# A change to a kernel

A Trainium2 kernel in raw Bass. Each change is traced through the code before it is run; then its result is given, and at the end why.

## The inputs

From the reference program:

~~~python
kernel_name = 'mk_lm_tower_d2_tok_ids512_r4_522131'
~~~

The reference program's inputs, by name, type and shape:

~~~text
x: int32 [64, 256]
L0_tok_weight: float32 [8000, 128]
L0_attn_Wqkv: float32 [384, 128]
L0_attn_temperature: float32 [8, 1, 1]
L0_attn_Wproj: float32 [128, 128]
L0_attn_bproj: float32 [128]
L0_ffn_W_router: float32 [128, 32]
L0_ffn_b_router: float32 [32]
L0_ffn_W_up: float32 [8, 128, 341]
L0_ffn_b_up: float32 [8, 341]
L0_ffn_W_down: float32 [32, 341, 128]
L0_ffn_b_down: float32 [32, 128]
L1_attn_Wq: float32 [128, 1024]
L1_attn_Wk: float32 [128, 1024]
L1_attn_Wv: float32 [128, 1024]
L1_attn_Wo: float32 [1024, 128]
L1_attn_bo: float32 [128]
L1_ffn_gate_w: float32 [128, 8]
L1_ffn_gate_b: float32 [8]
L1_ffn_w1: float32 [8, 128, 256]
L1_ffn_b1: float32 [8, 256]
L1_ffn_w2: float32 [8, 256, 128]
L1_ffn_b2: float32 [8, 128]
~~~

## The kernel

This version passes the check below. Parts that the changes do not touch are left out, as marked.

~~~python
from contextlib import ExitStack
import concourse.bass as bass
from concourse import mybir
F32 = mybir.dt.float32
F16 = mybir.dt.float16
F32R = mybir.dt.float32r
BF16 = mybir.dt.bfloat16
U32 = mybir.dt.uint32
U16 = mybir.dt.uint16
I32 = mybir.dt.int32
ALU = mybir.AluOpType
ACT = mybir.ActivationFunctionType
AX = mybir.AxisListType
P = 128
C = 128
# ... lines 16 to 28 left out
H1 = 8
# ... lines 30 to 32 left out
PORTS = ((0, 14), (14, 22), (22, 27), (27, 30), (30, 31))
ND = PORTS[-1][1]
NKA = 3
NK = len(PORTS)
XR, WR, YR = 11, 8, 4
# ... lines 38 to 45 left out
RING = END0 + WR
# ... lines 47 to 64 left out
    def __init__(self, eng, sem, base=0):
        self.eng, self.sem, self.base, self.n = eng, sem, base, 0
# ... lines 67 to 71 left out
def lm_tower(nc, x, L0_tok_weight, L0_attn_Wqkv, L0_attn_temperature, L0_attn_Wproj, L0_attn_bproj,
# ... lines 73 to 75 left out
    with ExitStack() as ctx:
        def sb(name, shape, dt=F32):
            return ctx.enter_context(nc.sbuf_tensor(name, shape, dt))
        def sem(name):
            return ctx.enter_context(nc.semaphore(name))
        bank = [ctx.enter_context(nc.psum_tensor(f"bank{n}", [P, 512], F32)) for n in range(8)]
# ... lines 82 to 92 left out
        ident = sb("ident", [P, P])
# ... lines 94 to 148 left out
        before = sb("before", [P, P])
# ... lines 150 to 203 left out
        causal = sb("causal", [P, 3 * P])
        wT = sb("wT", [P, 3, C])
        wqk = sb("wqk", [P, H1, C])
        wvo = sb("wvo", [P, H1, C])
# ... lines 208 to 220 stand in the diff
        rinv = sb("rinv", [P, 4, 2])
        pr_flat = pr_place[:].rearrange("p k n -> p (k n)")
        pr = pr_flat[:, 0:15 * P].rearrange("p (k n) -> p k n", k=5)
        prT = pr_flat[:, 15 * P:21 * P].rearrange("p (k n) -> p k n", k=2)
# ... lines 225 to 288 left out
        with ExitStack() as early:
            def sbe(name, shape):
                return early.enter_context(nc.sbuf_tensor(name, shape, F32))
# ... lines 292 to 295 left out
        wqk_part = [sb(f"wqk_part{k}", [P, H1, C], F32R) for k in range(2)]
        wvo_part = [sb(f"wvo_part{k}", [P, H1, C], F32R) for k in range(2)]
        x_part = [sb(f"x_part{k}", [P, 2, 2 * P], F32R) for k in range(2)]
# ... lines 299 to 360 left out
        ac_ready = sem("ac_ready")
        dn_mm = sem("dn_mm")
# ... lines 363 to 370 stand in the diff
        fold_ready = sem("fold_ready")
        h2_in = [sem(f"h2_in{p}") for p in range(2)]
# ... lines 373 to 376 left out
        xT3_ready = sem("xT3_ready")
        part_ready = sem("part_ready")
# ... lines 379 to 384 stand in the diff
        max_ready = sem("max_ready")
        exp_ready = sem("exp_ready")
# ... lines 387 to 389 left out
        prT_mm = sem("prT_mm")
        prT_ready = sem("prT_ready")
        head_mm = sem("head_mm")
        h3_ready = sem("h3_ready")
# ... lines 394 to 400 stand in the diff
        def t_bank(u):
            return bank[6] if u < TWO_T and u % 2 else bank[5]
        def there(u, count=NB * H1):
            return not isinstance(u, int) or 0 <= u < count
        consts4 = sem("consts4")
# ... lines 406 to 409 left out
        xT4_ready = sem("xT4_ready")
        gate_mm = sem("gate_mm")
        lg4_ready = sem("lg4_ready")
# ... lines 413 to 445 left out
        def gated(i):
            return 0 <= i < NG
        STEPS, STEP_AT, STEP_END = place_steps()
        U = NB * H1
# ... lines 450 to 453 left out
        for t, u in SLOT_OF.items():
            early = u - 4 if t < RING + WR else max(u - 4 - min(3, (t - RING - WR + 2) // 2), (PORTS[portion_of(t)][1] + 1) * 2 * H1 + H1 + 1)
# ... lines 456 to 508 left out
        def _(sp):
# ... lines 510 to 550 left out
            sp.wait_ge(consts4, 10 + 3 * NK)
# ... lines 552 to 578 left out
            def make_bundle():
                sp.wait_ge(w_c, 16 * (12 + NK))
# ... lines 581 to 620 left out
            def load_end(t):
                k, q = portion_of(t), t - RING
                j = t - UNIT0[k]
                if q == 0:
                    sp.wait_ge(head_mm, U)
# ... lines 626 to 651 left out
            def store_h(n):
                sp.wait_ge(h3_ready, n + 1)
                sp.dma_start(h3buf_b[bass.ds(n, 1)].rearrange("a p j c -> (a p) j c"), h3[:, n % 2]).then_inc(h3_out[n % 2], 16)
# ... lines 655 to 685 left out
        def _(pool):
            pool.memset(ident[:], 0.0).then_inc(consts, 1)
# ... lines 688 to 741 left out
            pool.iota(whichi[:], pattern=[[1, E1]], base=0, channel_multiplier=0).then_inc(consts4, 1)
            pool.iota(desti[:], pattern=[[1, 2], [2 * P, TG]], base=0, channel_multiplier=2).then_inc(consts4, 1)
            pool.memset(padrow[:, 0:C + 1], 0.0).then_inc(consts4, 1)
            pool.memset(padrow[:, C + 1:XW].bitcast(U32), NOWHERE).then_inc(consts4, 1)
            for k in range(NK):
                pool.iota(row0[:, k], pattern=[[REGS[k], E1]], base=BASES[k], channel_multiplier=0).then_inc(consts4, 1)
                pool.iota(ui[:, k:k + 1], pattern=[[0, 1]], base=BASES[k], channel_multiplier=UT).then_inc(consts4, 1)
            pool.wait_ge(consts4, 4 + 2 * NK)
            pool.tensor_copy(which[:], whichi[:]).then_inc(consts4, 1)
            for k in range(NK):
                pool.tensor_copy(nextrow[:, k], row0[:, k]).then_inc(consts4, 1)
            pool.tensor_copy(row0f[:], row0[:]).then_inc(consts4, 1)
            pool.tensor_copy(dest[:], desti[:]).then_inc(consts4, 1)
            pool.tensor_copy(uf[:], ui[:]).then_inc(consts4, 1)
            pool.tensor_copy(onesb[:], ones[:]).then_inc(consts4, 1)
            pool.tensor_copy(beforeb[:], before[:]).then_inc(consts4, 1)
            pool.memset(causal[:], 0.0).then_inc(consts4, 1)
            pool.tensor_copy(identb[:], ident[:]).then_inc(consts4, 1)
            pool.wait_ge(consts4, 12 + 3 * NK)
            for k in (0, 2):
                pool.affine_select(out=causal[:, k * P:(k + 1) * P], in_=causal[:, k * P:(k + 1) * P], compare_op=ALU.is_ge,
                                   fill=-BIG, base=0, pattern=[[-1, P]], channel_multiplier=1).then_inc(consts4, 1)
# ... lines 764 to 831 left out
            def normalise(u, h):
                pool.wait_ge(rinv_ready, u + 1)
                pool.tensor_scalar(pr[:, u % PRN, 0:P], pr[:, u % PRN, 0:P], rinv[:, h % 4, 0:1], None, ALU.mult)
                pool.tensor_scalar(pr[:, u % PRN, P:3 * P], pr[:, u % PRN, P:3 * P], rinv[:, h % 4, 1:2], None, ALU.mult)\
                    .then_inc(pr_ready_pool, 1)
            def adding(u, later):
                for d in range(2):
                    if u - 2 - d in RESULT_AT and u - d < U:
                        add_rows(RESULT_AT[u - 2 - d], 2 * d + later)
                    if u - 4 - d in RESULT_AT and u - 2 - d < U:
                        add_residual(RESULT_AT[u - 4 - d], 2 * d + later)
            for u in range(NI * 2 * H1):
                n, h = u // H1, u % H1
                i, p = n // 2, n % 2
                if 0 <= u - N_LAG < POOL_NORM:
# ... lines 847 to 854 stand in the diff
                if u - 2 in STEP_AT and STEPS[STEP_AT[u - 2]][2] is not None:
                    give_unit(STEPS[STEP_AT[u - 2]][2])
                adding(u, 1)
            for q in range(YR):
                pool.wait_ge(z_out[q], given(UNIT0[NK], q))
        @block.scalar
        def _(act):
            act.wait_ge(consts, 7)
            act.wait_ge(prep_t, 1)
            act.activation(ids[:], bank[0][:, 0:P], ACT.Copy).then_inc(ids_ready, 1)
            act.wait_ge(prep_t, 5)
            act.activation(wqkvT[:], bank[1][:, 0:3 * C], ACT.Copy).then_inc(prep_c, 1)
            act.activation(wprojT[:], bank[2][:, 0:C], ACT.Copy).then_inc(prep_c, 1)
            act.wait_ge(prep_t, 7)
            act.activation(headc[:], bank[3][:, 0:H0], ACT.Copy).then_inc(prep_c, 1)
            act.activation(mtemp[:], bank[4][:, 0:P], ACT.Copy).then_inc(prep_c, 1)
            def normalise(dst, src, a):
                for j in range(TG):
                    ins = act.activation(dst[:, j, 0:C], src[:, j], ACT.Identity, bias=nm[:, a, j:j + 1], scale=rs[:, a, j:j + 1])
                return ins
            def first_norm(g, w, p):
                if not isinstance(g, int) or g >= 2:
# ... lines 877 to 880 left out
            def second_turned(g, p):
                act.wait_ge(x2T_mm, g + 1)
                act.activation(x2T[:, p], bank[4 * p + 3][:, :], ACT.Copy).then_inc(x2T_ready, 1)
            def router_exp(g, p):
                act.wait_ge(lg_sub, g + 1)
                act.activation(lg[:, p], lg[:, p], ACT.Exp).then_inc(lg_exp, 1)
            def probs_turned(g, p):
                act.wait_ge(pT_mm, g + 1)
                act.activation(kb[:, bass.ds(g * P, P)], bank[4 * p + 3][:, 0:P], ACT.Copy).then_inc(pT_ready, 1)
            def one(v, w):
                i = 2 * v + w
                g0, r0 = 2 * i, 2 * (i - 1)
                for p in range(2):
                    act.wait_ge(xT_mm, g0 + p + 1)
                    act.activation(xT[:, p], bank[4 * p][:, :], ACT.Copy).then_inc(xT_ready, 1)
                for p in range(2):
                    for m in range(2):
# ... lines 898 to 900 left out
                        act.activation(vv[:, p, 2 * m:2 * m + 2, 0:C], b2[:, :, C:2 * C], ACT.Copy).then_inc(kv_ready, 1)
# ... lines 902 to 916 left out
                for p in range(2):
                    act.wait_ge(oT_mm, g0 + p + 1)
                    act.activation(oT[:, p], bank[4 * p + 1][:, :], ACT.Copy).then_inc(oT_ready, 1)
# ... lines 920 to 934 left out
            for k in range(0, 8, 2):
                act.wait_ge(pcT_mm, k + 1)
                act.activation(pc[:, 4 * k:4 * k + 4], bank[k][:, :].rearrange("p (e t) -> p e t", e=4), ACT.Copy).then_inc(pc_ready, 1)
            act.wait_ge(bup_mm, 1)
            act.activation(bupT[:, 0:2], bank[1][:, 0:16].rearrange("p (k u) -> p k u", k=2), ACT.Copy).then_inc(bup_ready, 1)
            act.activation(bupT[0:FCH[2], 2], bank[1][0:FCH[2], 16:24], ACT.Copy).then_inc(bup_ready, 1)
            words = kb[:].bitcast(U16)
            act.wait_ge(pT_ready, NG)
            act.activation(half16[:, HALF:2 * HALF], words[:, 2 * HALF + 1::2], ACT.Copy).then_inc(cnt_act_ready, 1)
            act.wait_ge(cnt_act_ready, 1)
            for b in range(COUNTS - 1):
                act.wait_ge(cand_ready, b + 1)
                act.activation(junk[:, DTOK:], half16[:, DTOK:], ACT.Sign, bias=cand[:, b % 2:b % 2 + 1], scale=-1.0 / unit_of(b),
                               accum_out=cnta[:, 0:1]).then_inc(cnt_act_ready, 1)
                h, part = b // 3, b % 3
                if h < H1 and part == 1:
                    act.wait_ge(wT_mm, h + 1)
                    act.activation(wT[:], bank[2][:, 0:3 * C].rearrange("p (k c) -> p k c", k=3), ACT.Copy).then_inc(wT_ready, 1)
                if 1 <= h <= H1 and part == 0:
                    act.wait_ge(fold_mm, h)
                    act.activation(wqk[:, h - 1], bank[3][:, 0:C], ACT.Copy, scale=float(C) ** -0.5).then_inc(fold_ready, 1)
                    act.activation(wvo[:, h - 1], bank[3][:, C:2 * C], ACT.Copy).then_inc(fold_ready, 1)
                if b == 3 * H1 + 1:
                    act.wait_ge(bup_mm, 2)
                    act.activation(b1T[:].rearrange("p x k -> p k x"), bank[2][:, 0:2 * E1].rearrange("p (k x) -> p k x", k=2), ACT.Copy)
            act.wait_ge(bup_ready, 2)
            act.wait_ge(consts, 17)
            def rows_turned(e):
                act.wait_ge(xeT_mm, e + 1)
                act.activation(xeT[:], bank[0][:, :], ACT.Copy).then_inc(xeT_ready, 1)
            def hidden(v, last):
                if not first(v):
                    act.wait_ge(ac_ready, 12 * v)
                act.activation(bupg[:, 0:2], bupT[:, 0:2, bass.ds(v, 1)].rearrange("p k a -> p (k a)"), ACT.Copy).then_inc(bup_ready, 1)
                act.activation(bupg[0:FCH[2], 2:3], bupT[0:FCH[2], 2, bass.ds(v, 1)], ACT.Copy).then_inc(bup_ready, 1)
                act.wait_ge(bup_ready, 4 + 2 * v)
                for q in range(4):
                    e = 4 * v + q
                    for k in range(3):
                        act.wait_ge(up_mm, 3 * e + k + 1)
                        act.activation(ac[0:FCH[k], k], bank[1 + k][0:FCH[k], :], ACT.Silu, bias=bupg[0:FCH[k], k:k + 1])\
# ... lines 976 to 980 left out
            for v in range(1, NU - 1):
                hidden(v, False)
# ... lines 983 to 1011 stand in the diff
                act.activation(xT4, bank[GBANK][:, :], ACT.Copy).then_inc(xT4_ready, 1)
            def gaps(g):
                act.wait_ge(gap_ready, g + 1)
                act.activation(tw[:, 1], gap[:], ACT.Exp).then_inc(gap_exp, 1)
            def unit_step(c):
                x, up, down = STEPS[c]
                act.wait_ge(xy_mm, c + 1)
                if x is not None:
                    act.activation(xTu[:, x % 2], xy_bank(c)[:, 0:P], ACT.Copy).then_inc(xTu_ready, 1)
                if down is not None:
                    if down >= 2:
                        act.wait_ge(yu_ready, down - 1)
                    act.activation(yw[:, down % 2], xy_bank(c)[:, P:2 * P], ACT.Copy, scale=xu_at(down)[:, C:C + 1])\
                        .then_inc(yw_ready, 1)
                if up is not None:
                    act.wait_ge(upu_mm, up + 1)
                    for k in range(2):
                        ins = act.activation(hTu[:, up % 3, k], up_bank(c)[:, k * P:(k + 1) * P], ACT.Relu,
                                             bias=wu_at(up)[:, F1 + 2 * C + k:F1 + 2 * C + k + 1])
                    ins.then_inc(hTu_ready, 1)
            def dense_hidden(x):
                for k in range(2):
# ... lines 1034 to 1036 left out
                    act.activation(hd_at(x, k), bank[SBANK[k]][:, :], ACT.Relu, bias=b1T[:, x, k:k + 1]).then_inc(ac_ready, 1)
            def dense_gates_turned():
                act.wait_ge(xT4_mm, NG + 1)
                act.activation(gTd, bank[SBANK[0]][0:E1, :], ACT.Copy).then_inc(xT4_ready, 1)
# ... lines 1041 to 1047 left out
            def heads(i):
                for p in range(2):
                    n = 2 * i + p
                    for h in range(H1):
# ... lines 1052 to 1054 left out
                        for t in LOADS.get(u, ()):
                            if t >= RING and (t - RING) % 2:
                                if t - RING < WR:
                                    act.wait_ge(head_mm, U)
# ... lines 1059 to 1062 left out
                        if u == DENSE_END:
                            dense_gates_turned()
                        if (p, h) == (1, 1) and gated(i - 1):
# ... lines 1066 to 1072 stand in the diff
                                .then_inc(vo_ready, 1)
                        if h == 5 and n + 1 < NB:
# ... lines 1075 to 1080 stand in the diff
                heads(i)
        @block.vector
        def _(dve):
# ... lines 1084 to 1096 left out
            def three_parts(row, out, width):
                low = lg[:, 0].rearrange("p j e -> p (j e)")[:, 0:width]
# ... lines 1099 to 1101 left out
                for k in range(3):
                    bias.done(dve.tensor_copy(cut, src))
                    bias.wait()
                    if k == 0:
                        bias.done(dve.tensor_scalar(part, cut, ident[:, 0:1], None, ALU.mult))
# ... lines 1107 to 1109 left out
                    bias.wait()
                    src = low
                bias.done(dve.tensor_copy(out[:].rearrange("p (j c) -> p j c", j=TG), part.unsqueeze(1).to_broadcast([P, TG, width])))
                bias.wait()
            bias = Steps(dve, bias_step)
# ... lines 1115 to 1303 left out
            dve.tensor_scalar(diag[:, 1], ident[0:E0, 0:E0], quota[0:E0, 0:1], None, ALU.mult).then_inc(diag_ready, 1)
# ... lines 1305 to 1332 left out
            def number(e, q, n):
# ... lines 1334 to 1337 left out
                for c in range(TG):
                    row = bank[5 + c // 2][:, (c % 2) * (P + 1):(c % 2) * (P + 1) + P]
                    ins = dve.tensor_scalar(junk[:, c * P:(c + 1) * P], row, slotc[:, c:c + 1], tbase[:, c:c + 1], ALU.is_le, ALU.add,
                                            accum_out=cnt4[:, c:c + 1])
# ... lines 1342 to 1390 left out
            def sum_rest(n):
                dve.wait_ge(h2_ready, 2 * n + 1)
                dve.tensor_tensor(hx[:, n % 4], hx[:, n % 4], hparts[:, n % 2, 2], ALU.subtract).then_inc(h2_ready, 1)
# ... lines 1394 to 1407 left out
            def prep_norm(n, p):
                prep_now["steps"].wait()
                if not first(n):
                    dve.wait_ge(xT3_mm, n)
                for j in range(2):
# ... lines 1413 to 1422 stand in the diff
                    dve.wait_ge(pr_ready_pool, min(u - 3, POOL_NORM))
                dve.reciprocal(rinv[:, h % 4], rsum[:, h % 4]).then_inc(rinv_ready, 1)
            def norm_first(u, h):
                dve.wait_ge(rinv_ready, u + 1)
                dve.tensor_scalar(pr[:, u % PRN, 0:P], pr[:, u % PRN, 0:P], rinv[:, h % 4, 0:1], None, ALU.mult)
# ... lines 1428 to 1440 stand in the diff
                hh = h3[:].rearrange("p q j c -> p (q j) c")
                dve.wait_ge(h3_ready, 2 * g + 2)
# ... lines 1443 to 1453 left out
            def gate_norm(g):
                gate_steps["now"].wait()
                hh = h3[:].rearrange("p q j c -> p (q j) c")
                if g >= 2:
                    dve.wait_ge(spread, 128 * (g - 1))
                for j in range(TG):
                    ins = dve.tensor_scalar(xr4s[g % 2][:, 0, j, 0:C], hh[:, j], mv4[:, j, 0:1], r4[:, 0, j:j + 1], ALU.subtract, ALU.mult)
                ins.then_inc(xn4_ready, 1)
            def gate_logits(g):
                dve.wait_ge(gate_mm, g + 1)
                dve.tensor_tensor(lg4[:], bank[GBANK][:, 0:TG * E1].rearrange("p (j x) -> p j x", j=TG),
                                  gb[:].unsqueeze(1).to_broadcast([P, TG, E1]), ALU.add).then_inc(lg4_ready, 1)
            def gate_top(g):
                n_ = gate_steps["now"]
                dve.wait_ge(lg4_ready, g + 1)
# ... lines 1469 to 1477 left out
                dve.tensor_tensor(gap[:], top[:, :, 1], top[:, :, 0], ALU.subtract).then_inc(gap_ready, 1)
# ... lines 1479 to 1528 left out
            def gate_place(g):
                n_ = gate_steps["now"]
                dve.wait_ge(rank_mm, g + 1)
                n_.done(dve.tensor_tensor(rk[:], bank[VBANK][:, 0:TG * E1].rearrange("p (j x) -> p j x", j=TG),
                                          nextrow[:, portion(g)].unsqueeze(1).to_broadcast([P, TG, E1]), ALU.add))
                n_.wait()
                dve.tensor_tensor(nextrow[:, portion(g)], nextrow[:, portion(g)], bank[VBANK][:, TG * E1:(TG + 1) * E1], ALU.add).then_inc(rank_read, 1)
            def gate_place_rest(g):
# ... lines 1537 to 1541 left out
                n_.done(dve.tensor_reduce(posf[:], posm[:], AX.X, ALU.add))
# ... lines 1543 to 1547 left out
                gate_steps["per"] = n_.n
            for k, (w, part) in enumerate(((wqk, wqk_part), (wvo, wvo_part))):
                dve.wait_ge(part_ready, k + 1)
# ... lines 1551 to 1557 stand in the diff
            prep_stats(0, 0, 0)
            for k in range(ROOT):
                prep_root(k)
            prep_norm(0, 0)
            assert prep_now["steps"].n == PREP
            def finish(n, q, i, p):
                dve.wait_ge(head_mm, H1 * n + H1)
                if not isinstance(n, int) or n >= 2:
                    dve.wait_ge(h3_out[q], 16 * (i - 1 + p))
                dve.tensor_tensor(h3[:, q], bank[OBANK][:, 0:2 * P].rearrange("p (j c) -> p j c", j=2), hx[:, n % 4], ALU.add)\
                    .then_inc(h3_ready, 1)
            TABLE_PARTS = 7
            def table(k, r):
# ... lines 1571 to 1573 left out
                if r == 0:
                    n_.done(dve.tensor_copy(ends[0:1, k], nextrow[0:1, k]))
                    n_.done(dve.tensor_tensor(nun[:], nextrow[:, k], row0f[:, k], ALU.subtract))
                elif r == 1:
                    n_.done(dve.tensor_scalar(nuni[:], nun[:], float(UT - 1), None, ALU.add))
                elif r == 2:
                    n_.done(dve.tensor_scalar(nuni[:], nuni[:], 7, None, ALU.logical_shift_right))
                elif r == 3:
# ... lines 1582 to 1615 left out
            def slots(i):
                for p in range(2):
                    n = 2 * i + p
                    for h in range(H1):
                        u = H1 * n + h
                        if h in (1, 2, 3) and n + 1 < NB:
                            root = [prep_root, 5 * (h - 1), 1, 1]
                        elif p == 0 and h in (6, 7) and gated(i - 1):
# ... lines 1624 to 1626 left out
                        def root_step(root=root):
                            for _ in range(root[2]):
                                root[0](root[1])
                                root[1] += 1
# ... lines 1631 to 1636 stand in the diff
                        if there(u - N_LAG):
# ... lines 1638 to 1643 stand in the diff
                        root_step()
# ... lines 1645 to 1652 stand in the diff
                        if h == 2 and n + 2 < NB:
                            sum_rest(n + 2)
                        if h == 0 and n + 1 < NB:
# ... lines 1656 to 1663 stand in the diff
                            GATE_SLOTS[p, h](i - 1)
                        if (p, h) == (0, 0) and 0 <= i - 2 < ND:
# ... lines 1666 to 1672 left out
                        for k in range(NK):
                            if i == PORTS[k][1] + 1 and p == 0 and h < TABLE_PARTS:
                                table(k, h)
                        if u - LATE in RESULT_AT and u - LATE >= U:
                            results(RESULT_AT[u - LATE])
            split(0, 0)
# ... lines 1679 to 1687 left out
            for c in range(PORTS[NK - 1][0], ND):
                results(c)
        @block.tensor
        def _(pe):
            pe.wait_ge(consts, 7)
            pe.wait_ge(prep_c, 1)
            pe.transpose(bank[0][:, 0:P], idrowf[:], ident[:]).then_inc(prep_t, 1)
            pe.wait_ge(w_in, 16 * 6)
            pe.wait_ge(prep_c, 2)
            for k in range(3):
                pe.transpose(bank[1][:, k * P:(k + 1) * P], wqkv_n[:, k], ident[:]).then_inc(prep_t, 1)
            pe.transpose(bank[2][:, 0:P], wproj_n[:], ident[:]).then_inc(prep_t, 1)
            pe.transpose(bank[3][:, 0:H0], head[:], ident[0:H0, 0:H0]).then_inc(prep_t, 1)
# ... lines 1701 to 1716 left out
            def turn_probs(g, p):
                pe.wait_ge(pa_ready, g + 1)
                pe.transpose(bank[4 * p + 3][:, 0:P], pa[:, g * TG:(g + 1) * TG].rearrange("p j e -> p (j e)"), ident[:]).then_inc(pT_mm, 1)
            def one(v, w):
# ... lines 1721 to 1761 left out
                for p in range(2):
# ... lines 1763 to 1766 left out
                    if first(i) and p == 0:
                        pe.wait_ge(bias_step, BIAS_STEPS)
                        pe.wait_ge(consts4, 11 + 3 * NK)
# ... lines 1770 to 1801 left out
            def count(b):
                pieces = LAST_PIECES if b == COUNTS - 1 else PIECES
                for k, (c0, c1) in enumerate(pieces):
                    pe.wait_ge(cnt_ready, len(PIECES) * b + k + 1)
                    for c in range(c0, c1, P):
                        ins = pe.matmul(bank[0][:, 0:P], lanes16[:], junk[:, c:c + P], start=(c == 0), stop=(c + P == pieces[-1][1]),
                                        skip_group_check=True)
                if b < COUNTS - 1:
                    pe.wait_ge(cnt_act_ready, b + 2)
                    ins = pe.matmul(bank[0][:, 0:1], lanesh[:], cnta[:, 0:1], start=False, stop=True, skip_group_check=True)
# ... lines 1812 to 1815 left out
            for b in range(COUNTS):
# ... lines 1817 to 1819 left out
                elif b < COUNTS - 1:
                    keep_busy(4 if b // 3 >= H1 or b % 3 == 1 else 2)
                h, part = b // 3, b % 3
                if h < H1 and part == 0:
                    if h > 0:
                        pe.wait_ge(wT_ready, h)
                    for k, w in enumerate((wqn, wkn, wvn)):
                        ins = pe.transpose(bank[2][:, k * C:(k + 1) * C], w[:, h * C:(h + 1) * C], ident[:])
                    ins.then_inc(wT_mm, 1)
                if h < H1 and part == 2:
# ... lines 1830 to 1836 stand in the diff
                    for k in range(2):
                        ins = pe.transpose(bank[2][:, k * E1:(k + 1) * E1], b1n[:, k * P:(k + 1) * P], ident[0:E1, 0:E1])
# ... lines 1839 to 1899 left out
            pe.wait_ge(consts4, 14 + 3 * NK)
            PARTS = ((1, 0), (0, 1), (0, 0))
            def turned(n):
                pe.wait_ge(xn3_ready, n + 1)
                if not first(n):
                    pe.wait_ge(vo_ready, 4 * n)
# ... lines 1906 to 1919 stand in the diff
                else:
                    pe.wait_ge(pr_ready, u + 1 - POOL_NORM)
                if u >= 2:
                    pe.wait_ge(prT_ready, u - 1 if u < TWO_T else u)
                for k in range(3):
                    ins = pe.transpose(t_bank(u)[:, k * P:(k + 1) * P], pr[:, u % PRN, k * P:(k + 1) * P], ident[:])
                ins.then_inc(prT_mm, 1)
            def sums(u, h, p, n):
                o = bank[OBANK]
                if h == 0:
# ... lines 1930 to 1933 left out
                    pe.matmul(o[:, 0:2 * P], onesb[:], bproj3[:, 0:2 * C], start=True, stop=False, skip_group_check=True)
                    pe.wait_ge(vo_ready, 4 * n + 4)
                pe.wait_ge(prT_ready, u + 1)
                v0, v1 = (vo[:, p, j, h * C:(h + 1) * C] for j in range(2))
                pe.matmul(o[:, 0:P], prT[:, h % 2, 0:P], v0, start=False, stop=False, skip_group_check=True)
                pe.matmul(o[:, P:2 * P], prT[:, h % 2, P:2 * P], v0, start=False, stop=False, skip_group_check=True)
                pe.matmul(o[:, P:2 * P], prT[:, h % 2, 2 * P:3 * P], v1, start=False, stop=(h == H1 - 1),
                          skip_group_check=True).then_inc(head_mm, 1)
            def unit_step(c):
# ... lines 1943 to 1947 left out
                if x is not None:
# ... lines 1949 to 1952 left out
                    ins = pe.transpose(xy_bank(c)[:, 0:P], xu_at(x)[:, 0:C], ident[:])
# ... lines 1954 to 1967 left out
            def slots(i):
                for p in range(2):
# ... lines 1970 to 1997 stand in the diff
                            if h > 0:
                                pe.wait_ge(vo_ready, 4 * n + h)
                            for m, (a, b) in enumerate(PARTS):
                                ins = pe.matmul(bank[VBANK][:, :], x_part[b][:, p, (h % 2) * P:(h % 2 + 1) * P],
                                                wvo_part[a][:, 4 * (h // 2):4 * (h // 2) + 4], start=(m == 0), stop=(m == 2))
                            ins.then_inc(vo_mm, 1)
                        if there(u - T_LAG):
# ... lines 2005 to 2013 stand in the diff
                            gate_ranks(i - 1)
                        if u == U + H1:
                            pe.wait_ge(prT_ready, U)
                            pe.wait_ge(h3_ready, NB)
# ... lines 2018 to 2027 left out
            def dense_up(x):
                if x == 0:
                    pe.wait_ge(xT4_ready, NG)
                    pe.wait_ge(w_c, 16 * (16 + NK))
                    pe.wait_ge(exp_ready, U)
                else:
                    pe.wait_ge(ac_ready, UPS + 2 * x)
                for k in range(2):
                    pe.matmul(bank[SBANK[k]][:, :], w1d[:, x, k * P:(k + 1) * P], xT4, start=True, stop=True).then_inc(up_mm, 1)
            def dense_down(x):
                pe.wait_ge(ac_ready, UPS + 2 * x + 2)
                if x == 0:
                    pe.wait_ge(rank_read, ND)
                    pe.wait_ge(vo_ready, 4 * NB)
                if x == 1:
                    pe.wait_ge(lg4_ready, NG)
# ... lines 2044 to 2050 left out
            def dense_turn():
                pe.wait_ge(mask_ready, NG)
                pe.wait_ge(ac_ready, UPS + 2 * E1)
                for j in range(TG):
                    ins = pe.transpose(bank[SBANK[0]][0:E1, j * P:(j + 1) * P], gmat[:, j], ident[:])
                ins.then_inc(xT4_mm, 1)
            def dense_biases():
                pe.wait_ge(xT4_ready, NG + 1)
# ... lines 2059 to 2062 left out
            def gate_turn(g):
                pe.wait_ge(xn4_ready, g + 1)
                for j in range(TG):
                    ins = pe.transpose(bank[GBANK][:, j * P:(j + 1) * P], xr4s[g % 2][:, 0, j, 0:C], ident[:])
                ins.then_inc(xT4_mm, 1)
            def gate_products(g):
                pe.wait_ge(xT4_ready, g + 1)
                for j in range(TG):
                    ins = pe.matmul(bank[GBANK][:, j * E1:(j + 1) * E1], xT4[:, j * P:(j + 1) * P], gw[:], start=True, stop=True)
                ins.then_inc(gate_mm, 1)
            def gate_ranks(g):
                pe.wait_ge(mask_ready, g + 1)
                pe.matmul(bank[VBANK][:, 0:TG * E1], beforeb[:], mask[:].rearrange("p j x -> p (j x)"), start=True, stop=True,
                          skip_group_check=True)
                for k in range(TG):
                    o = bank[VBANK][:, (k + 1) * E1:(TG + 1) * E1].rearrange("p (j x) -> p j x", x=E1)
# ... lines 2079 to 2087 stand in the diff
        'L0_ffn_W_router', 'L0_ffn_b_router', 'L0_ffn_W_up', 'L0_ffn_b_up', 'L0_ffn_W_down', 'L0_ffn_b_down',
        'L1_attn_Wq', 'L1_attn_Wk', 'L1_attn_Wv', 'L1_attn_Wo', 'L1_attn_bo', 'L1_ffn_gate_w', 'L1_ffn_gate_b',
        'L1_ffn_w1', 'L1_ffn_b1', 'L1_ffn_w2', 'L1_ffn_b2']
# ... lines 2091 to 2105 left out
~~~

## The check

Each version is built for the chip and then run in the instruction-level simulator with its race detector on. The run must end, and the outputs must be finite and agree with the reference within bounds. A version can fail by a data race, a semaphore race, a deadlock, NaN or inf, wrong values, a read of memory that it has not written, or a refusal by the build. The simulator fills memory that was never written with NaN and refuses most reads of bytes that still belong to an earlier tile.

## Change 1, to the kernel above

~~~diff
--- before.py
+++ after.py
@@ -208,13 +208,12 @@
         bo = sb("bo", [P, C])
         hx = sb("hx", [P, 4, 2, C])
         hparts = rows4[:].rearrange("p k j c -> p (k j c)")[:, 0:2 * NTAB * 2 * C].rearrange("p (q k j c) -> p q k j c", q=2, k=NTAB, j=2)
-        h3 = sb("h3", [P, 2, 2, C])
+        h3 = wqk[:].rearrange("p h c -> p (h c)")[:, 0:4 * C].rearrange("p (q j c) -> p q j c", q=2, j=2)
         st3 = sb("st3", [P, 2, 6])
         mv3 = sb("mv3", [P, 2, 2])
         r3 = sb("r3", [P, 3, 2])
         xn3 = sb("xn3", [P, 2, C])
-        xT3 = sb("xT3", [P, 2, 2 * P])
-        gT = sb("gT", [P, 2, 4 * P])
+        g_part = [sb(f"g_part{k}", [P, 2, 4 * P], F32R) for k in range(2)]
         vo = vo_place[:].rearrange("p (q j) n -> p q j n", q=2)
         nmax = sb("nmax", [P, 4, 2])
         rsum = sb("rsum", [P, 4, 2])
@@ -363,8 +362,6 @@
         ye_ready = sem("ye_ready")
         written = [sem(f"written{b}") for b in range(NTAB)]
         w_c = sem("w_c")
-        masks_begun = sem("masks_begun")
-        mask_set = sem("mask_set")
         wT_mm = sem("wT_mm")
         wT_ready = sem("wT_ready")
         fold_mm = sem("fold_mm")
@@ -379,6 +376,7 @@
         parts_split = sem("parts_split")
         g_mm = sem("g_mm")
         g_ready = sem("g_ready")
+        low_ready = sem("low_ready")
         vo_mm = sem("vo_mm")
         vo_ready = sem("vo_ready")
         s_mm = sem("s_mm")
@@ -394,7 +392,7 @@
         h3_out = [sem(f"h3_out{p}") for p in range(2)]
         NB = NTOK // (2 * P)
         GBANK, VBANK, SBANK, OBANK = 0, 2, (3, 4), 1
-        S_LAG, N_LAG, T_LAG, O_LAG = 1, 2, 4, 5
+        S_LAG, N_LAG, T_LAG, O_LAG = 2, 3, 5, 6
         PRN = 5
         POOL_NORM = (PORTS[0][1] + 2) * 2 * H1
         TWO_T = (PORTS[0][1] + 2) * 2 * H1 - 2 * T_LAG
@@ -847,8 +845,8 @@
                     normalise(u - N_LAG, (h - N_LAG) % H1)
                 adding(u, 0)
                 if gated(i - 2) and i <= ND and 1 <= h <= TG:
-                    if u - 1 <= U:
-                        pool.wait_ge(exp_ready, u - 1)
+                    if u - 2 <= U:
+                        pool.wait_ge(exp_ready, u - 2)
                     scatter(i - 2, p, h - 1)
                 if i == ND + 1 and p == 0:
                     scatter(ND - 1, h // TG, h % TG)
@@ -983,29 +981,21 @@
             hidden(NU - 1, True)
             def turned(n, p):
                 act.wait_ge(xT3_mm, n + 1)
-                act.activation(xT3[:, p], bank[VBANK][:, 0:2 * P], ACT.Copy)
                 act.activation(x_part[0][:, p], bank[VBANK][:, 0:2 * P], ACT.Copy).then_inc(xT3_ready, 1)
             def exps(u, h):
                 act.wait_ge(max_ready, u + 1)
-                if u >= PRN:
-                    act.wait_ge(prT_mm, u - PRN + 1)
-                s2 = bank[SBANK[h % 2]]
-                act.activation(pr[:, u % PRN, 0:P], s2[:, 0:P], ACT.Exp, bias=nmax[:, h % 4, 0:1],
+                act.activation(pr[:, u % PRN, 0:P], pr[:, u % PRN, 0:P], ACT.Exp, bias=nmax[:, h % 4, 0:1], scale=-1.0,
                                accum_out=rsum[:, h % 4, 0:1])
-                act.activation(pr[:, u % PRN, P:3 * P], s2[:, P:3 * P], ACT.Exp, bias=nmax[:, h % 4, 1:2],
+                act.activation(pr[:, u % PRN, P:3 * P], pr[:, u % PRN, P:3 * P], ACT.Exp, bias=nmax[:, h % 4, 1:2], scale=-1.0,
                                accum_out=rsum[:, h % 4, 1:2]).then_inc(exp_ready, 1)
-                if u + 2 < NB * H1:
-                    set_mask(u + 2)
-            def set_mask(u):
+            def probs_copied(u, h):
+                act.wait_ge(prT_mm, u + 1)
                 if u >= 2:
-                    act.wait_ge(exp_ready, u - 1)
-                act.activation(bank[SBANK[u % 2]][:, 0:3 * P], causal[:], ACT.Copy).then_inc(mask_set, 1)
+                    act.wait_ge(head_mm, u - 1)
+                act.activation(prT[:, h % 2], t_bank(u)[:, 0:3 * P], ACT.Copy).then_inc(prT_ready, 1)
             act.wait_ge(fold_ready, 2 * H1)
             act.activation(wqk_part[0][:], wqk[:], ACT.Copy).then_inc(part_ready, 1)
             act.activation(wvo_part[0][:], wvo[:], ACT.Copy).then_inc(part_ready, 1)
-            act.wait_ge(masks_begun, 2)
-            for u in range(2):
-                set_mask(u)
             turned(0, 0)
             def gates_turned(g):
                 act.wait_ge(xT4_mm, g + 1)
@@ -1066,7 +1056,7 @@
                             gates_turned(i - 1)
                         if h % 2 == 0 and n < NB:
                             act.wait_ge(g_mm, 4 * n + h // 2 + 1)
-                            act.activation(gT[:, h // 2 % 2], bank[GBANK][:, :], ACT.Copy).then_inc(g_ready, 1)
+                            act.activation(g_part[0][:, h // 2 % 2], bank[GBANK][:, :], ACT.Copy).then_inc(g_ready, 1)
                         if h < 4 and n < NB:
                             act.wait_ge(vo_mm, 4 * n + h + 1)
                             act.activation(vo[:, p, h % 2, (h // 2) * 512:(h // 2 + 1) * 512], bank[VBANK][:, :], ACT.Copy)\
@@ -1075,6 +1065,8 @@
                             turned(n + 1, 1 - p)
                         if there(u - S_LAG):
                             exps(u - S_LAG, (h - S_LAG) % H1)
+                        if there(u - T_LAG):
+                            probs_copied(u - T_LAG, (h - T_LAG) % H1)
                         if (p, h) == (1, 5) and gated(i - 1):
                             gaps(i - 1)
             for i in range(NI):
@@ -1413,10 +1405,16 @@
                     ins = dve.tensor_scalar(xn3[:, j], hx[:, n % 4, j], mv3[:, j, 0:1], r3[:, 0, j:j + 1], ALU.subtract, ALU.mult)
                 ins.then_inc(xn3_ready, 1)
             def maxima(u, h):
-                dve.wait_ge(s_mm, u + 1)
-                s2 = bank[SBANK[h % 2]]
-                dve.tensor_reduce(nmax[:, h % 4, 0:1], s2[:, 0:P], AX.X, ALU.max, negate=True)
-                dve.tensor_reduce(nmax[:, h % 4, 1:2], s2[:, P:3 * P], AX.X, ALU.max, negate=True).then_inc(max_ready, 1)
+                dve.wait_ge(s_mm, u // 2 + 1)
+                if u >= PRN:
+                    dve.wait_ge(prT_mm, u - PRN + 1)
+                early = bank[SBANK[1]][:, (h % 2) * P:(h % 2 + 1) * P]
+                late = bank[SBANK[0]][:, (h % 2) * 2 * P:(h % 2 + 1) * 2 * P]
+                dve.tensor_tensor_reduce(out=pr[:, u % PRN, 0:P], in0=early, in1=causal[:, 0:P], scale=-1.0, scalar=3e38,
+                                         op0=ALU.add, op1=ALU.min, accum_out=nmax[:, h % 4, 0:1])
+                dve.tensor_tensor_reduce(out=pr[:, u % PRN, P:3 * P], in0=late, in1=causal[:, P:3 * P], scale=-1.0,
+                                         scalar=3e38, op0=ALU.add, op1=ALU.min, accum_out=nmax[:, h % 4, 1:2])\
+                    .then_inc(max_ready, 1)
             def inverses(u, h):
                 dve.wait_ge(exp_ready, u + 1)
                 if u >= 4:
@@ -1428,13 +1426,12 @@
             def norm_rest(u, h):
                 dve.tensor_scalar(pr[:, u % PRN, P:3 * P], pr[:, u % PRN, P:3 * P], rinv[:, h % 4, 1:2], None, ALU.mult)\
                     .then_inc(pr_ready, 1)
-            def turn(u, h):
-                dve.wait_ge(prT_mm, u + 1)
-                if not isinstance(u, int) or u >= 2:
-                    dve.wait_ge(head_mm, u - 1)
-                dve.tensor_copy(prT[:, h % 2], t_bank(u)[:, 0:3 * P]).then_inc(prT_ready, 1)
+            def low(m):
+                dve.wait_ge(g_ready, m + 1)
+                dve.tensor_tensor(g_part[1][:, m % 2], bank[GBANK][:, :], g_part[0][:, m % 2].bitcast(F32), ALU.subtract)\
+                    .then_inc(low_ready, 1)
             gate_steps = {"per": 0}
-            dve.wait_ge(consts4, 10 + 3 * NK)
+            dve.wait_ge(consts4, 14 + 3 * NK)
             dve.wait_ge(w_c, 16 * 9)
             def gate_stats(g):
                 n_ = gate_steps["now"] = Steps(dve, d_step, gate_steps["per"] * g)
@@ -1551,7 +1548,7 @@
                 dve.tensor_tensor(part[1][:], w[:], part[0][:].bitcast(F32), ALU.subtract).then_inc(parts_split, 1)
             def split(n, p):
                 dve.wait_ge(xT3_ready, n + 1)
-                dve.tensor_tensor(x_part[1][:, p], xT3[:, p], x_part[0][:, p].bitcast(F32), ALU.subtract).then_inc(parts_split, 1)
+                dve.tensor_tensor(x_part[1][:, p], bank[VBANK][:, 0:2 * P], x_part[0][:, p].bitcast(F32), ALU.subtract).then_inc(parts_split, 1)
             for n in range(2):
                 sum_first(n)
                 sum_rest(n)
@@ -1631,6 +1628,8 @@
                             root[2], root[3] = root[3], root[2]
                         if (p, h) == (1, 3) and gated(i - 1):
                             gate_logits(i - 1)
+                        if h == 6 and n + 1 < NB:
+                            split(n + 1, 1 - p)
                         if (p, h) == (1, 7) and 0 <= i - 1 < ND:
                             gate_place(i - 1)
                         root_step()
@@ -1638,6 +1637,8 @@
                             inverses(u - N_LAG, (h - N_LAG) % H1)
                         if there(u - S_LAG):
                             maxima(u - S_LAG, (h - S_LAG) % H1)
+                        if h % 2 == 0 and n < NB:
+                            low(4 * n + h // 2)
                         root_step()
                         if there(u - N_LAG) and u - N_LAG >= POOL_NORM:
                             norm_first(u - N_LAG, (h - N_LAG) % H1)
@@ -1645,8 +1646,6 @@
                         if there(u - N_LAG) and u - N_LAG >= POOL_NORM:
                             norm_rest(u - N_LAG, (h - N_LAG) % H1)
                         root_step()
-                        if there(u - T_LAG):
-                            turn(u - T_LAG, (h - T_LAG) % H1)
                         root_step()
                         if h == 1 and n + 2 < NB:
                             sum_first(n + 2)
@@ -1656,8 +1655,6 @@
                             prep_stats(n + 1, 1 - p, i + p)
                         if h == 3 and n + 1 < NB:
                             prep_norm(n + 1, 1 - p)
-                        if h == 6 and n + 1 < NB:
-                            split(n + 1, 1 - p)
                         if h == O_LAG - 1 and there(u - O_LAG):
                             finish(n - 1, 1 - p, i, p)
                         if (p, h) in GATE_SLOTS and gated(i - 1):
@@ -1830,7 +1827,7 @@
                     pe.wait_ge(wT_ready, h + 1)
                     if h > 0:
                         pe.wait_ge(fold_ready, 2 * h)
-                    pe.matmul(bank[3][:, 0:C], wT[:, 0], wT[:, 1], start=True, stop=True)
+                    pe.matmul(bank[3][:, 0:C], wT[:, 1], wT[:, 0], start=True, stop=True)
                     pe.matmul(bank[3][:, C:2 * C], wT[:, 2], won[:, h], start=True, stop=True).then_inc(fold_mm, 1)
                 if b == 3 * H1:
                     pe.wait_ge(wT_ready, H1)
@@ -1906,14 +1903,22 @@
                 for j in range(2):
                     ins = pe.transpose(bank[VBANK][:, j * P:(j + 1) * P], xn3[:, j], ident[:])
                 ins.then_inc(xT3_mm, 1)
-            def scores(u, h, p, n):
-                s2 = bank[SBANK[h % 2]]
-                g = gT[:, h // 2 % 2, (h % 2) * 2 * P:(h % 2 + 1) * 2 * P]
-                pe.wait_ge(g_ready, 4 * n + h // 2 + 1)
-                pe.wait_ge(mask_set, u + 1)
-                pe.matmul(s2[:, 0:P], g[:, 0:P], xT3[:, p, 0:P], start=False, stop=True, skip_group_check=True)
-                pe.matmul(s2[:, P:3 * P], g[:, P:2 * P], xT3[:, p], start=False, stop=True, skip_group_check=True)\
-                    .then_inc(s_mm, 1)
+            def products(n, h, p):
+                for k in range(2):
+                    for m, (a, b) in enumerate(PARTS):
+                        ins = pe.matmul(bank[GBANK][:, k * 2 * P:(k + 1) * 2 * P], wqk_part[a][:, h + k], x_part[b][:, p],
+                                        start=(m == 0), stop=(m == 2))
+                ins.then_inc(g_mm, 1)
+            def scores(m, p):
+                pe.wait_ge(low_ready, m + 1)
+                if m >= 1:
+                    pe.wait_ge(max_ready, 2 * m)
+                for k, (a, b) in enumerate(PARTS):
+                    pe.matmul(bank[SBANK[1]][:, 0:2 * P], x_part[b][:, p, 0:P],
+                              g_part[a][:, m % 2].rearrange("c (k t) -> c k t", k=2)[:, :, 0:P], start=(k == 0), stop=(k == 2))
+                for k, (a, b) in enumerate(PARTS):
+                    ins = pe.matmul(bank[SBANK[0]][:, :], x_part[b][:, p, P:2 * P], g_part[a][:, m % 2], start=(k == 0), stop=(k == 2))
+                ins.then_inc(s_mm, 1)
             def turns(u, h):
                 if u < POOL_NORM:
                     pe.wait_ge(pr_ready_pool, u + 1)
@@ -1970,28 +1975,16 @@
                     n = 2 * i + p
                     for h in range(H1):
                         u = H1 * n + h
-                        if h == 0 and n < NB:
-                            pe.wait_ge(parts_split, n + 3)
                         if (p, h) == (1, 1) and gated(i - 1):
-                            pe.wait_ge(g_ready, min(4 * n + 1, 4 * NB))
+                            pe.wait_ge(low_ready, min(4 * n + 1, 4 * NB))
                             gate_turn(i - 1)
                         if (p, h) == (1, 3) and gated(i - 1):
-                            pe.wait_ge(g_ready, min(4 * n + 2, 4 * NB))
+                            pe.wait_ge(low_ready, min(4 * n + 2, 4 * NB))
                             gate_products(i - 1)
-                        if h % 2 == 0 and n < NB:
-                            if (p, h) == (1, 2) and gated(i - 1):
-                                pe.wait_ge(xT4_ready, i)
-                            if (p, h) == (1, 4) and gated(i - 1):
-                                pe.wait_ge(lg4_ready, i)
-                            for k in range(2):
-                                for m, (a, b) in enumerate(PARTS):
-                                    ins = pe.matmul(bank[GBANK][:, k * 2 * P:(k + 1) * 2 * P], wqk_part[a][:, h + k], x_part[b][:, p],
-                                                    start=(m == 0), stop=(m == 2))
-                            ins.then_inc(g_mm, 1)
                         if h == 5 and n + 1 < NB:
                             turned(n + 1)
-                        if there(u - S_LAG):
-                            scores(u - S_LAG, (h - S_LAG) % H1, p if h >= S_LAG else 1 - p, n if h >= S_LAG else n - 1)
+                        if h % 2 == 0 and there(u - S_LAG):
+                            scores((u - S_LAG) // 2, p if h >= S_LAG else 1 - p)
                         if h < 4 and n < NB:
                             if h == 0 and p == 0 and gated(i - 2):
                                 pe.wait_ge(rank_read, i - 1)
@@ -2005,9 +1998,20 @@
                             turns(u - T_LAG, (h - T_LAG) % H1)
                         if there(u - O_LAG):
                             sums(u - O_LAG, (h - O_LAG) % H1, p if h >= O_LAG else 1 - p, n if h >= O_LAG else n - 1)
+                        if h == 7 and n + 1 < NB:
+                            pe.wait_ge(parts_split, n + 4)
+                            pe.wait_ge(low_ready, 4 * n + 4)
+                            products(n + 1, 0, 1 - p)
+                        elif h % 2 and h < 7 and n < NB:
+                            if (p, h) == (1, 1) and gated(i - 1):
+                                pe.wait_ge(xT4_ready, i)
+                            if (p, h) == (1, 3) and gated(i - 1):
+                                pe.wait_ge(lg4_ready, i)
+                            pe.wait_ge(low_ready, 4 * n + h // 2 + 1)
+                            products(n, h + 1, p)
                         if (p, h) == (1, 6) and gated(i - 1) and i - 1 < ND:
                             if n + 1 < NB:
-                                pe.wait_ge(xT3_ready, n + 2)
+                                pe.wait_ge(parts_split, n + 4)
                             if n >= NB:
                                 pe.wait_ge(vo_ready, 4 * NB)
                                 pe.wait_ge(rank_read, i - 1)
@@ -2079,9 +2083,9 @@
                     ins = pe.matmul(o, onesb[:], mask[:, k].unsqueeze(1).to_broadcast([P, TG - k, E1]), start=False, stop=True,
                                     skip_group_check=True)
                 ins.then_inc(rank_mm, 1)
-            for k in range(2):
-                pe.matmul(bank[SBANK[k]][:, 0:3 * P], ident[:], causal[:], start=True, stop=True).then_inc(masks_begun, 1)
             turned(0)
+            pe.wait_ge(parts_split, 3)
+            products(0, 0, 0)
             for i in range(NI):
                 slots(i)
 _INS = ['x', 'L0_tok_weight', 'L0_attn_Wqkv', 'L0_attn_temperature', 'L0_attn_Wproj', 'L0_attn_bproj',
~~~

### Trace

1. The hunks, in diff order.
- h3 becomes a view of `wqk`, xT3 and gT go, `g_part` (two F32R, [P,2,512]) comes.
- masks_begun and mask_set go; low_ready comes.
- S/N/T/O lags 1,2,4,5 become 2,3,5,6; TWO_T follows T_LAG.
- Pool's scatter wait moves from `u - 1` to `u - 2`.
- ACT: no xT3 write, exp in place on pr with scale -1, set_mask gone, new probs_copied (was DVE `turn`), and g goes to `g_part[0]`.
- DVE: maxima by tensor_tensor_reduce, new `low`, consts4 wait 14+3NK, split reads bank 2 and moves up.
- PE: fold operands swapped, new products and scores, waits on low_ready and parts_split.

2. Space. Removed: h3 2048, xT3 2048, gT 4096 = 8192 bytes per partition. Added: 2 x 2 x 512 x 4 = 8192. Net zero.

3. h3 over wqk. The view takes 512 of wqk's 1024 floats. Last printed readers of wqk are ACT's `act.activation(wqk_part[0][:], wqk[:]` and DVE's part[1] subtraction. DVE writes h3 first in `finish(0,...)` after head_mm 8. That follows PE's parts_split wait of 3, hence both reads. Other views of wqk, if any, are in lines left out.

4. Algebra of the swap. Old fold was [cq, ck]; `wT[:, 1], wT[:, 0]` gives [ck, cq]. products then yields g[cq, key token]. scores has lhsT = x_part queries, so rows are queries and columns keys. Bank 4 gets queries 0:128 with `[:, :, 0:P]` keys for two heads (256 columns). Bank 3 gets queries 128:256 with all 512 columns. maxima reads bank 4 at `(h % 2) * P` and bank 3 at `(h % 2) * 2 * P`: these match. causal's blocks 0 and 2 are the triangles and block 1 is zero, which matches pr's layout. The scale of wqk is unchanged.

5. Softmax sign. Taking scale after op0, out = -(s+mask), and the min gives -max. exp(-1 * out + nmax) = exp(s+mask-max). If scale applied before op0 the mask would have the wrong sign; the Trainium skill does not say, and the printed form fits only the first reading. Operands: one PSUM input and one SBUF input, output in SBUF; the PSUM page allows one PSUM tensor input.

6. Is causal written before DVE reads it? consts4 counts 4+2NK, then 1, NK, five copies to 10+3NK, memset and identb to 12+3NK, and two affine_selects to 14+3NK. `dve.wait_ge(consts4, 14 + 3 * NK)` covers both, and Pool issues them early with no printed need of DVE.

7. GBANK. products(0,0,0) waits parts_split 3 (two weights and split(0)). ACT copies m=0, then g_ready 1; low(0) waits for it, so ACT and DVE reads of bank 0 do not overlap. At h=1, products(0,2) waits low_ready 1; h=3 waits 2, h=5 waits 3; h=7 waits parts_split n+4 = 4 and low_ready 4. split(1) is the fourth increment. Middle trip n=5, h=7: parts_split 9 = 2 + splits 0..6, correct. Last, n=NB-1: h=7 issues nothing, and low stops at 4*NB. Gate use: (1,1) waits low_ready 4n+1, then products waits xT4_ready i; (1,3) waits 4n+2, then lg4_ready i. Bank 0 alternates in order.

8. g_part reuse. ACT writes g_part[0][m%2] after g_mm m+1. products(m) sits at the end of PE slot 2m-1, after scores(m-2) at slot 2m-2, and matmuls complete in program order. It also waited low_ready m, so low(m-2) is finished. `low(m)` writes part 1 after g_ready.

9. Bank 2. The old h=0 wait on parts_split is gone, and split now reads bank 2. Could vo's matmul overwrite it? The preceding products(n,0) waited parts_split n+3 in the slot before, or at the start. gate_ranks at (1,6) now waits parts_split n+4. DVE's split(n+1) stands early in slot 6 and needs only ACT's slot 5. ACT's and DVE's reads are ordered by xT3_ready.

10. x_part reuse. Block n+1 overwrites x_part[1-p] at slot 8n+5. The last scores of n-1, m=4n-1, is at slot 8n, and its vo products are earlier still. turned(n+1) follows on PE, and xT3_mm carries the order to ACT and then DVE.

11. Score banks 3 and 4. scores(m) waits max_ready 2m, so maxima(2m-1) is through. Earlier-phase readers: the removed masks matmuls stood at this same PE point and started the banks; the new writes come later. dense_up waits exp_ready U, which implies max_ready U.

12. pr, nmax, rsum. maxima(u) waits prT_mm u-4, so transposes of u-5 are complete. nmax[u%4] was read by exps(u-4), and inverses(u-1), earlier in DVE's slot, waited exp_ready u. rsum[u%4] was read by inverses(u-4), before max_ready u+1.

13. prT and banks 5/6. probs_copied(u) waits prT_mm u+1 and head_mm u-1, so sums(u-2) has read the buffer. PE's turns waits prT_ready u-1 or u. TWO_T remains even, and the move to bank 5 finds prT_ready at TWO_T. The last use of bank 6 moves one slot earlier; the unit steps' first wait is left out.

14. Cycle check in slot s. PE scores(s-2) needs low from DVE slot s-2 and maxima from slot s-1. DVE maxima(s-2) needs scores in PE slot s and turns(s-7). ACT exps(s-2) needs DVE slot s. PE turns(s-5) needs norm at DVE/Pool slot s-2. ACT probs_copied follows turns of the same slot. sums(s-6) needs ACT slot s-1. low needs ACT's copy of g early in slot s, whose product is from PE slot s-1. No cycle appears at s=0..6 or in the middle.

15. The tail. exps(U-1) moves to slot U+1. dense_up(0) waits xT4_ready NG, whose last gate turn is at U+9, so it comes later than the exps. PE at U+8 waits prT_ready U (ACT slot U+4) and h3_ready NB (finish at U+5). Both are earlier.

16. finish moves from h=4 to h=5. gate_stats waits h3_ready 2g+2 from the same queue. If GATE_SLOTS put it at (0,4) it would stand before finish. The table is left out; roots begin at (0,6), and finish precedes the GATE_SLOTS call within slot 5, so (0,5) works.

17. Pool. While Pool runs `normalise` (u-3 < POOL_NORM), `exp_ready, u - 2` is what normalise(u-3) already implies, and u-2 <= U bounds the target.

18. Weighing. No printed line yields a fault. Remaining risks are the reduce's scale order, the unseen GATE_SLOTS, and unseen views of wqk. The riskiest new access is DVE's split read of bank 2 against vo's matmul, closed by `pe.wait_ge(parts_split, n + 4)`. The forecast is a pass.

Verdict before the run: it passes the check (chance of passing: 77 in 100).

### Result

The version passed the check. It also gave the right result on a Trainium2 chip.

## Why change 1 passed

A near version failed with a data race:

~~~text
PsumBankConflict: PSUM bank conflict (core 0): PE WRITE(bank0) and the earlier DVE READ(bank0) both use PSUM bank 0, partitions 0-31, and nothing orders them: the earlier instruction is DVE instruction #2279 and engine PE is only synchronized with DVE instructions through #2278.
Prior Instruction I-27227 : DVE TensorTensor wait:S[g_ready]>=4 out=[dt.float32r@g_part1_set+512:[[1024, 128], [1, 512]]] in=[dt.float32@bank0_set:[[512, 128], [1, 512]], dt.float32@g_part0_set+512:[[1024, 128], [1, 512]]] op=AluOpType.subtract  update:S[low_ready]++1
[cut]
~~~

From that version to this one:

~~~diff
--- before.py
+++ after.py
@@ -2001,4 +2001,5 @@
                         if h == 7 and n + 1 < NB:
                             pe.wait_ge(parts_split, n + 4)
+                            pe.wait_ge(low_ready, 4 * n + 4)
                             products(n + 1, 0, 1 - p)
                         elif h % 2 and h < 7 and n < NB:
~~~

The change moves the first `wqk` products of block n+1, `products(n + 1, 0, 1 - p)`, to the end of slot h=7 of block n, where they overwrite `bank[GBANK]`, bank 0. DVE's `low(4 * n + 3)` reads that bank in slot 6.

The neighbouring `pe.wait_ge(parts_split, n + 4)` does not cover this read. It counts `split(n + 1, 1 - p)`, which DVE issues earlier in slot 6, before `low`. The line that keeps the order is `pe.wait_ge(low_ready, 4 * n + 4)`. `scores` waits for the same count only in the next slot, after the overwrite.

The near version lacks just that line. Its blamed read waits for `g_ready` >= 4 and writes the second half of `g_part1`, so it is `low(3)`, with n=0. The PE write is likely the first matmul of `products(1, 0, 1)`. PE was ordered only through #2278, likely the second reduce of `maxima(4)`: `exps(4)` waits for it, `probs_copied(1)` follows on ACT, and `sums(1)` waits for that.

The deciding rule is the PSUM page's: TensorE and VectorE may not touch one bank and quadrant at once. The message applies it to bank 0, partitions 0-31. The near version on a chip is not run.

The trace in hindsight. The forecast was right. Step 7 decided it: it lists the h=7 waits as "parts_split n+4 = 4 and low_ready 4", which orders the bank 0 overwrite after `low(3)`. It does not say that `parts_split` alone would leave that read open, and step 18 ranks bank 2's `split` read as riskier. 

Step 5 guessed the order of scale and `op0`; the pass supports that reading. Step 16 rested on the left-out GATE_SLOTS, step 13 on the left-out first wait of the unit steps, and step 3 on possible unseen views of `wqk`. The pass settles these doubts for this run.

To carry over. When products that overwrite a PSUM bank are issued earlier on PE, check that PE waits for the last DVE reader of that bank. A semaphore raised by an earlier DVE instruction in the same slot does not cover a later read.
